# A change to a kernel

A Trainium2 kernel in raw Bass. Each change is traced through the code before it is run; then its result is given, and at the end why.

## The inputs

The reference program's inputs, by name, type and shape:

~~~text
L0_attn_x: float32 [16, 256, 128]
L0_attn_qkv_w: float32 [128, 384]
L0_attn_qkv_b: float32 [384]
L0_attn_out_w: float32 [128, 128]
L0_attn_out_b: float32 [128]
L0_attn_g_attn: float32 [128]
L0_attn_b_attn: float32 [128]
L0_attn_g1: float32 [128]
L0_attn_b1: float32 [128]
L0_attn_g2: float32 [128]
L0_attn_b2: float32 [128]
L0_attn_w_ctx: float32 [128, 128]
L0_attn_w_x: float32 [128, 128]
L0_attn_b_inl: float32 [128]
L0_attn_ff_w1: float32 [128, 512]
L0_attn_ff_b1: float32 [512]
L0_attn_ff_w2: float32 [512, 128]
L0_attn_ff_b2: float32 [128]
L0_ffn_up: float32 [8, 256, 128]
L0_ffn_gate: float32 [8, 256, 128]
L0_ffn_down: float32 [8, 128, 256]
L0_ffn_router: float32 [8, 128]
L0_ffn_w_up_s: float32 [256, 128]
L0_ffn_w_gate_s: float32 [256, 128]
L0_ffn_w_down_s: float32 [128, 256]
L0_c: float32 [16, 128]
L0_wmod: float32 [128, 768]
L1_attn_Wp: float32 [128, 40]
L1_attn_bp: float32 [40]
L1_attn_Wv: float32 [128, 128]
L1_attn_Wo: float32 [128, 128]
L1_ffn_router_w: float32 [128, 8]
L1_ffn_up_w: float32 [7, 128, 512]
L1_ffn_gate_w: float32 [7, 128, 512]
L1_ffn_down_w: float32 [7, 512, 128]
L1_ffn_shared_up_w: float32 [128, 512]
L1_ffn_shared_gate_w: float32 [128, 512]
L1_ffn_shared_down_w: float32 [512, 128]
L1_c: float32 [16, 128]
L1_wmod: float32 [128, 768]
~~~

## The kernel

This version passes the check below. Parts that the changes do not touch are left out, as marked.

~~~python
import concourse.bass as bass
from concourse import mybir
from contextlib import ExitStack
FP32 = mybir.dt.float32
BF16 = mybir.dt.bfloat16
ALU = mybir.AluOpType
ACT = mybir.ActivationFunctionType
AX_X = mybir.AxisListType.X
P = 128
BATCH, SEQ, D = 16, 256, 128
TOK = BATCH * SEQ
CH = 512
NCH = TOK // CH
BPC = CH // SEQ
HEADS0, HD0 = 16, 8
# ... lines 16 to 29 left out
def adaln_kernel(nc, a):
    ctx = ExitStack()
    with ctx:
        def sb(name, shape, dt=FP32):
            return ctx.enter_context(nc.sbuf_tensor(name, shape, dt))
        def sem(name):
            return ctx.enter_context(nc.semaphore(name))
# ... lines 37 to 42 left out
        ident = sb("ident", [P, P])
        identb = sb("identb", [P, P], BF16)
        center = sb("center", [P, P])
        meanm = sb("meanm", [P, P])
        maskqk = sb("maskqk", [P, P], BF16)
        above = sb("above", [P, SEQ])
        maskkq = sb("maskkq", [P, P], BF16)
        qmask = sb("qmask", [P, 4])
        prefix = sb("prefix", [P, P])
        before = sb("before", [P, P])
        ones = sb("ones", [P, P])
        rank = sb("rank", [P, 8])
        upto = sb("upto", [P, 8, 8])
        tile_starts = sb("tile_starts", [P, 40])
        tile_ids = sb("tile_ids", [P, 40])
        beforeb = sb("beforeb", [P, P], BF16)
        onesb = sb("onesb", [P, P], BF16)
# ... lines 60 to 66 stand in the diff
        w1 = sb("w1", [P, FF])
# ... lines 68 to 74 stand in the diff
        mod = sb("mod", [P, 2, 6, BATCH])
        gsg = sb("gsg", [P, 4, BATCH])
        gab = sb("gab", [P, 4, BATCH])
        g1s = sb("g1s", [P, 2])
        wpv = sb("wpv", [P, HEADS1 * DEPTH + D])
        bp = sb("bp", [P, 2, HEADS1 * DEPTH])
        wo1 = sb("wo1", [P, 2, D])
        region = sb("region", [P, 2 * (E0 + 1) * HID0])
        VAW = 2 * HEADS0 * 32 + 32
        va1 = region[:, 0:8 * HEADS1 * 32].rearrange("p (a n h c) -> p a n h c", a=4, n=2, c=32)
        up0 = region[:, 0:(E0 + 1) * HID0].rearrange("p (e h) -> p e h", e=E0 + 1)
        gate0 = region[:, (E0 + 1) * HID0:].rearrange("p (e h) -> p e h", e=E0 + 1)
        down0 = sb("down0", [P, E0 + 1, HID0 // P, D])
        rw0 = sb("rw0", [P, 8])
        up1 = H[:, 0:(E1 + 1) * HID1].rearrange("p (e h) -> p e h", e=E1 + 1)
        gate1 = ATT[:, 0:(E1 + 1) * HID1].rearrange("p (e h) -> p e h", e=E1 + 1)
        down1 = XS[:, 0:(E1 + 1) * HID1].rearrange("p (e j d) -> p e j d", e=E1 + 1, d=D)
        rw1 = sb("rw1", [P, 8])
        sqb = sb("sqb", [P, 4, CH])
        rsb = sb("rsb", [P, 4, CH])
        xnb = sb("xnb", [P, 4, CH])
# ... lines 96 to 98 left out
        mx = sb("mx", [P, 2, 2, 4, 4])
# ... lines 100 to 104 left out
        av, rec, ao = sqb[:, 0, :], rsb[:, 0, :], xnb[:, 0, :]
# ... lines 106 to 124 left out
        pos = sb("pos", [P, TILES], mybir.dt.int32)
        eid = sb("eid", [P, 40], mybir.dt.int32)
        padded = sb("padded", [P, 16], mybir.dt.int32)
        slot_in = sb("slot_in", [P, RING, ROW])
        slot_out = xnb[:, 2:4, :].rearrange("p a (b d) -> p (a b) d", d=D)
        rows = [H[:, :].rearrange("p (t c) -> p t c", c=ROW), region[:, 0:TILES * ROW].rearrange("p (t c) -> p t c", c=ROW)]
        sorted_rows = [nc.dram_tensor(f"sorted_rows{l}", (SLOTS * P, ROW), FP32) for l in range(2)]
        token_rows = [nc.dram_tensor(f"token_rows{l}", (TOK + SLOTS * P, D), FP32) for l in range(2)]
        PS = ctx.enter_context(nc.psum_tensor("PS", [P, 8, CH], FP32))
        C_QB, C_KB, C_OUTB, C_GA, C_BA, C_G1, C_B1, C_G2, C_B2, C_INL, C_FB2 = range(11)
        def col(n):
            return cols[:, n:n + 1]
        ld_s, ld_a, ld_b, ld_m0, ld_l1, ld_m1 = [sem(f"ld_{n}") for n in ("s", "a", "b", "m0", "l1", "m1")]
        ld_c = [sem(f"ld_c{l}") for l in range(2)]
        credit = sem("credit")
        mod_silu, mod_ps, mod_step = sem("mod_silu"), sem("mod_ps"), sem("mod_step")
        ln_cen, ln_sq, ln_var, ln_lv, ln_rs, ln_xn, ln_out = [sem("ln_" + n) for n in ("cen", "sq", "var", "lv", "rs", "xn", "out")]
# ... lines 142 to 149 stand in the diff
            sem("b_" + n) for n in ("zv", "z", "va", "ez", "lv", "logits", "lf", "w", "lw", "st")]
        b_s, b_p, b_cut, b_av, b_cp, b_sh, b_inv, b_on, b_pj, b_x = [
            sem("b_" + n) for n in ("s", "p", "cut", "av", "cp", "sh", "inv", "on", "pj", "x")]
        RS = [{n: sem(f"r{l}_{n}") for n in (
            "xt", "logits", "s_gate", "onehot", "counts", "step", "pos",
            "dispatched", "s_up", "s_silu", "s_hidden", "s_sum", "s_x",
            "back", "x")} for l in range(2)]
        slot_sems = {n: sem("r_" + n) for n in ("xt_even", "xt_odd", "eid", "xk", "xf", "gate", "up", "wgate", "wup", "silu", "hidden", "down", "y")}
        r_load, r_sent = [sem(f"r_load{n}") for n in range(RING)], [sem(f"r_sent{n}") for n in range(RING)]
        for l in range(2):
            RS[l].update(slot_sems, load=r_load, sent=r_sent)
        chunk_in = [sem(f"chunk_in{n}") for n in range(NCH)]
        r_fill, r_fix = sem("r_fill"), sem("r_fix")
        st_out = sem("st_out")
        va_ones, wo_zero = sem("va_ones"), sem("wo_zero")
        block = ctx.enter_context(nc.Block())
        LN_AT = (0, 1, 2, 3), (4, 5)
        LN_AT3 = (0, 1, 2), (4, 5)
        LN_AT_U = (6, 7, 4), (5,)
        LATE_AT = (2, 3)
        AHEAD = 4
        XT = (3, 7)
        A_PST, A_PSO, A_PSM = 3, 6, 7
        A_UNITS = 8 * BATCH
        A_LAG = 11
        A_STEPS = 8 * (BATCH + 2)
        F_H, F_Y = 6, 7
        def u_bank(q):
            return 4 + (q % 4 if q < 4 * STEPS else q % 2)
# ... lines 179 to 186 stand in the diff
        B_PSO, B_PSX = 6, 7
        ZV = HEADS1 * DEPTH + D
# ... lines 189 to 195 stand in the diff
        LOADS_AT = [[(n - r + RING - 1) // RING for r in range(RING)] for n in SLOTS_AT]
        def of_slot(l, k):
            return 16 * (l * LOADS_AT[0][k % RING] + k // RING + 1)
        @block.sync
        def _(sp):
            def tokens(k):
                s = slice(k * CH, (k + 1) * CH)
                sp.dma_start(X[:, s], a["xT"][:, s]).then_inc(chunk_in[k], 16)
            sp.dma_start(center[:, :], a["center"]).then_inc(ld_s, 16)
            tokens(0)
            sp.dma_start(meanm[:, :], a["meanm"]).then_inc(ld_s, 16)
            tokens(1)
            sp.dma_start(cT[:, :, :], a["cT"]).then_inc(ld_c[0], 16)
            sp.dma_start(wmod[:, 0, :], a["wmod"][:, 0, :]).then_inc(ld_c[0], 16)
            for k in range(2, NCH):
# ... lines 211 to 224 stand in the diff
                             (rank, a["rank"]), (before, a["before"]), (ones, a["ones"]), (upto, a["upto"]),
                             (tile_starts, a["tile_starts"]), (tile_ids, a["tile_ids"]), (token_ids, a["token_ids"])):
                sp.dma_start(dst[...], src).then_inc(ld_m0, 16)
            for dst, src in ((wpv[:, 0:HEADS1 * DEPTH], a["wp"]), (wpv[:, HEADS1 * DEPTH:], a["wv1"]), (bp[:, :, :], a["bp"]),
                             (prefix[:, :], a["prefix"])):
                sp.dma_start(dst, src).then_inc(ld_l1, 16)
            sp.wait_ge(wo_zero, 1)
            for head in range(HEADS1):
                p = 32 * (head % 4)
                sp.dma_start(wo1[p:p + HD1, head // 4, :], a["wo1"][head * HD1:(head + 1) * HD1, :]).then_inc(ld_l1, 16)
            sp.dma_start(rw1[:, :], a["rw1"]).then_inc(ld_m1, 16)
# ... lines 236 to 247 stand in the diff
            sp.wait_ge(i_h, NCH)
            for dst, src in ((gate1, a["gate1"]), (down1, a["down1"])):
                sp.dma_start(dst, src).then_inc(ld_m1, 16)
            def tiles(l):
                q = RS[l]
                sp.wait_ge(q["dispatched"], 16 * TILES)
                for k in range(SLOTS_AT[l]):
                    r = k % RING
                    if k >= RING:
                        sp.wait_ge(q["xk"], l * SLOTS + k - RING + 1)
                        sp.wait_ge(q["y"], l * SLOTS + k - RING + 1)
                        sp.wait_ge(q["sent"][r], of_slot(l, k - RING))
                    sp.dma_start(slot_in[:, r, :], sorted_rows[l][k * P:(k + 1) * P, :]).then_inc(q["load"][r], 16)
            def returned(l):
                q = RS[l]
                sp.wait_ge(q["s_x"], NCH - 1)
                for r in range(RING):
                    sp.wait_ge(q["sent"][r], 16 * sum(n[r] for n in LOADS_AT[:l + 1]))
                for n in range(NCH):
                    if n == NCH - 1:
                        sp.wait_ge(q["s_up"], NCH * MOE[l]["NH"])
                    sp.dma_start(N[:, n * CH:(n + 1) * CH].rearrange("p (n d) -> p n d", d=D),
                                 token_rows[l][n * CH:(n + 1) * CH, :].rearrange("(n p) d -> p n d", p=P)
                                 ).then_inc(chunk_in[n], 16)
            tiles(0)
            sp.dma_start(up1, a["up1"]).then_inc(ld_m1, 16)
# ... lines 274 to 276 left out
            for t in range(NCH):
                sp.wait_ge(RS[1]["x"], t + 1)
                sp.dma_start(a["out"][:, t * CH:(t + 1) * CH], X[:, t * CH:(t + 1) * CH]).then_inc(st_out, 16)
            sp.wait_ge(st_out, 16 * NCH)
        @block.tensor
        def _(pe):
            def ln(call, src, ready=None, between=None, at=LN_AT, first=0, last=NCH):
                def centre(k):
# ... lines 285 to 287 left out
                    nc.tensor.matmul(PS[:, at[0][k % len(at[0])], :], center[:, :], src[:, k * CH:(k + 1) * CH],
# ... lines 289 to 312 left out
               lambda k: modulation(0) if k == 0 else modulation(1) if k == 6 else None)
            def idle(n, bank, width=CH):
                for _ in range(n):
                    nc.tensor.matmul(PS[:, bank, 0:width], center[:, :], wmod[:, 0, 0:width], start=True, stop=True)
            def project_qk(b):
                if b:
                    pe.wait_ge(a_va, b)
                pe.wait_ge(ln_out, LNO + 9 + b // BPC)
                x = N[:, b * SEQ:(b + 1) * SEQ]
                nc.tensor.matmul(PS[:, A_PSM, 0:SEQ], wqkv[:, 0:D], x, start=True, stop=True)
                nc.tensor.matmul(PS[:, A_PSM, SEQ:2 * SEQ], wqkv[:, D:2 * D], x, start=True, stop=True).then_inc(a_qkps, 1)
            def first_batch(k):
                if k == 4:
                    pe.wait_ge(ld_a, LD_A)
                    project_qk(0)
            ln(LN_ATTN, H, lambda k: pe.wait_ge(ln_out, LNO + k + 1), first_batch)
            def project_v(b):
                if b:
                    pe.wait_ge(a_m, b)
                else:
                    pe.wait_ge(a_k, 1)
                for n in range(2):
                    m = nc.tensor.matmul(PS[:, A_PSM, n * D:(n + 1) * D], N[:, b * SEQ + n * P:b * SEQ + (n + 1) * P],
                                         wqkv[:, 2 * D:3 * D], start=True, stop=True)
                m.then_inc(a_vps, 1)
            def transpose_maxima(b):
                pe.wait_ge(a_sp, b + 1)
                if b >= 3:
                    pe.wait_ge(a_att, b - 2)
                else:
                    pe.wait_ge(a_k, b + 2)
                for n, block in enumerate((0, 1, 1)):
                    m = nc.tensor.matmul(PS[:, A_PSM, n * P:(n + 1) * P], mxs[:, block, :], identb[:, :],
                                         start=True, stop=True)
                m.then_inc(a_mt, 1)
            def out_project(b):
                pe.wait_ge(a_on, b + 1)
                if b + 4 < BATCH:
                    pe.wait_ge(a_k, b + 5)
                elif b == BATCH - 4:
                    pe.wait_ge(a_va, BATCH)
                elif b == BATCH - 3:
                    pe.wait_ge(a_m, BATCH)
# ... lines 356 to 364 stand in the diff
                r = slice(32 * j, 32 * j + 32)
                if low:
                    nc.tensor.matmul(PS[:, bank, SEQ:SEQ + P], qm[r, b % 3, g, 0:P], kf[r, b % 3, 0:P],
                                     start=True, stop=True).then_inc(a_s, 1)
                else:
                    if t < 2:
                        pe.wait_ge(ln_xn, 8 * LN_ATTN + 10 + t)
                    if 2 * t + n >= 3:
                        pe.wait_ge(a_mx, 2 * t + n - 2)
                    nc.tensor.matmul(PS[:, bank, 0:SEQ], qm[r, b % 3, g, P:SEQ], kf[r, b % 3, :], start=True, stop=True)
            def minus_maxima(v):
                b, g, pair = v // 8, v % 8 // 2, (2 * (v % 2), 2 * (v % 2) + 1)
                if v == 0:
                    pe.wait_ge(mod_step, 11)
                    pe.wait_ge(ln_xn, 8 * LN_ATTN + 12)
                if v % 8 == 0:
# ... lines 381 to 387 left out
                b, g = v // 8, v % 8 // 2
                for n in range(2):
                    j, bank = 2 * (v % 2) + n, A_PST + (2 * v + n) % 3
                    r = slice(32 * j, 32 * j + 32)
                    if high:
                        m = nc.tensor.matmul(PS[:, bank, SEQ:SEQ + P], kf[r, b % 3, P:SEQ], qm[r, b % 3, g, P:SEQ],
                                             start=False, stop=True, skip_group_check=True)
                    else:
                        m = nc.tensor.matmul(PS[:, bank, 0:SEQ], kf[r, b % 3, 0:P], qm[r, b % 3, g, :],
                                             start=False, stop=True, skip_group_check=True)
                if high:
                    m.then_inc(a_t, 1)
            def weigh(w):
                b, g = w // 4, w % 4
                pe.wait_ge(a_cut, 2 * w + 2)
                if g == 0:
# ... lines 404 to 413 stand in the diff
                m.then_inc(a_av, 1)
            idle(1, A_PSO)
            for t in range(A_STEPS):
                b, u, v = t // 8, t % 8, t - A_LAG
                rows_on, keys_on = t < A_UNITS, 0 <= v < A_UNITS
                if u % 2 == 0 and b < BATCH:
                    pe.wait_ge(a_q, 4 * b + u // 2 + 1)
                if keys_on:
                    minus_maxima(v)
                if rows_on:
                    row_scores(t, 0, False)
                if keys_on:
                    key_scores(v, False)
                if rows_on:
                    row_scores(t, 1, False)
                    row_scores(t, 0, True)
                    row_scores(t, 1, True)
                if keys_on:
                    key_scores(v, True)
                if v < 0:
# ... lines 434 to 439 stand in the diff
                    idle(3, 0)
                if u == 1 and 1 <= b <= BATCH:
                    transpose_maxima(b - 1)
                if u == 3 and b < BATCH:
                    project_v(b)
                if u == 5 and b + 1 < BATCH:
                    project_qk(b + 1)
                if t in OUT_STEPS:
                    out_project(OUT_STEPS[t])
            idle(1, 0)
            pe.wait_ge(a_h, BATCH)
            ln(LN_G1, H)
            pe.wait_ge(ld_b, 80)
            pe.wait_ge(i_w, 1)
            def pull(q):
                half, n, k = q // (4 * STEPS), q // 4 % STEPS, q % 4
                s = slice((4 * half + k) * CH, (4 * half + k + 1) * CH)
                if n == 0:
                    if half:
                        pe.wait_ge(i_u, q - 3)
                    else:
                        pe.wait_ge(ln_out, LNO + 8 * LN_G1 + k + 1)
# ... lines 462 to 471 left out
            def widen(j):
# ... lines 473 to 479 left out
                nc.tensor.matmul(PS[:, F_H, :], w1[:, j % 4 * P:(j % 4 + 1) * P], N[:, t * CH:(t + 1) * CH],
# ... lines 481 to 497 left out
            for t in range(NCH // 2, NCH):
                pe.wait_ge(ln_out, LNO + 8 * LN_G2 + t + 1)
                for j in range(FF // P):
# ... lines 501 to 503 left out
                    nc.tensor.matmul(PS[:, j, :], w1[:, j * P:(j + 1) * P], N[:, t * CH:(t + 1) * CH],
# ... lines 505 to 511 left out
            def moe(c):
# ... lines 513 to 515 left out
                def logits(k):
                    pe.wait_ge(ln_out, LNO + 8 * c["ln"] + k + 1)
                    for n in range(4):
                        m = nc.tensor.matmul(PS[:, 6, (4 * k + n) * 8:(4 * k + n + 1) * 8],
                                             N[:, k * CH + n * P:k * CH + (n + 1) * P], c["rw"][:, :], start=True, stop=True)
                    if k == NCH - 1:
                        m.then_inc(q["logits"], 1)
                def turn_rows(k):
                    if k >= 2:
                        pe.wait_ge(q["xt_odd" if k % 2 else "xt_even"], l * NCH // 2 + k // 2)
                    for n in range(4):
                        m = nc.tensor.transpose(PS[:, XT[k % 2], n * P:(n + 1) * P], N[:, k * CH + n * P:k * CH + (n + 1) * P],
# ... lines 528 to 538 left out
                def shared_in(j):
                    x = N[:, j // NH * CH:(j // NH + 1) * CH]
# ... lines 541 to 622 left out
            def turn_back(l, k):
# ... lines 624 to 627 left out
                for n in range(4):
                    m = nc.tensor.transpose(PS[:, 6 + k % 2, n * P:(n + 1) * P], N[:, k * CH + n * P:k * CH + (n + 1) * P],
                                            ident[:, :])
                m.then_inc(q["back"], 1)
            pe.wait_ge(ld_m0, LD_M0)
# ... lines 633 to 644 left out
            pe.wait_ge(va_ones, 7)
# ... lines 646 to 737 left out
        def _(act):
# ... lines 739 to 746 left out
            def ln(call, between=None, at=LN_AT, late=False, first=0, last=NCH, ahead=None):
# ... lines 748 to 754 left out
                for k in range(first, last):
                    t = 8 * call + k
                    act.wait_ge(ln_var, t + 1)
                    nc.scalar.activation(rsb[:, k % 4, :], PS[:, at[1][k % len(at[1])], :], ACT.Ln, bias=EPS).then_inc(ln_lv, 1)
                    if k + 2 < last and not late:
                        square(k + 2)
                    act.wait_ge(ln_lv, t + 3)
                    nc.scalar.activation(rsb[:, k % 4, :], rsb[:, k % 4, :], ACT.Exp, scale=-0.5).then_inc(ln_rs, 1)
                    if k + 2 < last and late:
                        square(k + 2)
                    if between:
                        between(k)
            nc.scalar.preload_act_table_set(LN_EXP)
            ln(LN_MODA0, ahead=exp_c)
            def take_qk(b):
                act.wait_ge(a_qkps, b + 1)
                if b >= 2:
                    act.wait_ge(a_q, 4 * (b - 1))
                if b >= 3:
                    act.wait_ge(a_t, 8 * (b - 2))
                nc.scalar.activation(qs[:, b % 2, :], PS[:, A_PSM, 0:SEQ], ACT.Identity, bias=col(C_QB))
# ... lines 776 to 781 stand in the diff
                    act.wait_ge(a_t, 8 * (b - 1))
                nc.scalar.activation(mrow[:, b % 2, :], PS[:, A_PSM, 0:3 * P], ACT.Copy).then_inc(a_m, 1)
            def exps(v):
                w, j = v // 2, 2 * (v % 2)
                act.wait_ge(a_t, v + 1)
                if w >= 2:
                    act.wait_ge(a_av, w - 1)
                for n in range(2):
                    nc.scalar.activation(pw[:, w % 2, j + n, :], PS[:, A_PST + (2 * v + n) % 3, 0:3 * P],
                                         ACT.Exp).then_inc(a_p, 1)
            def keep_weighed(b):
                act.wait_ge(a_av, 4 * b + 4)
                if b:
# ... lines 795 to 811 stand in the diff
                    exps(v)
                if u == 1 and 1 <= b <= BATCH:
# ... lines 814 to 819 stand in the diff
                    take_qk(b + 1)
                if t in OUT_STEPS:
                    add_bias(OUT_STEPS[t])
            ln(LN_G1)
            def bend(q):
                act.wait_ge(i_p, q + 1)
                if 4 <= q < 4 * STEPS:
                    act.wait_ge(i_v, q - 3)
                elif q >= 4 * STEPS + 2:
                    act.wait_ge(i_v, q - 1)
                elif q == 4 * STEPS:
                    act.wait_ge(ln_xn, 8 * LN_G2 + 7)
                nc.scalar.activation(PS[:, u_bank(q), :], PS[:, q % 4, :], ACT.Tanh, bias=col(C_INL)).then_inc(i_u, 1)
            def gelu(j, bank):
                act.wait_ge(f_h, j + 1)
                if j % 4 == 0:
                    act.wait_ge(f_y, j // 4 + 1)
                nc.scalar.activation(sqb[:, j % 4, :], PS[:, bank, :], ACT.Gelu, bias=b1c[:, j % 4:j % 4 + 1]).then_inc(f_g, 1)
# ... lines 838 to 851 left out
            def moe(c):
                NH, HID, l, q = c["NH"], c["HID"], c["l"], RS[c["l"]]
                def keep_rows(k):
                    act.wait_ge(q["xt"], k + 1)
                    nc.scalar.activation(rows[l][:, 4 * k:4 * k + 4, 0:D], PS[:, XT[1], :].rearrange("p (n d) -> p n d", d=D),
                                         ACT.Copy).then_inc(q["xt_odd"], 1)
# ... lines 858 to 875 left out
                def weight(k):
# ... lines 877 to 880 left out
                    nc.scalar.activation(slot_out[:, k % OUTS, :], PS[:, 6, 0:D], ACT.Copy,
# ... lines 882 to 885 left out
                def fetch_gate(k, e):
                    nc.scalar.activation(wgate[:, k % 2, 0:HID], gate_f[:, bass.ds(e, HID)], ACT.Copy).then_inc(q["wgate"], 1)
# ... lines 888 to 909 left out
            def copy_sums(b):
                act.wait_ge(b_w, b + 1)
                nc.scalar.activation(lw[:, b % 2, :, :].rearrange("p g t -> p (g t)"), PS[:, 5, :], ACT.Copy).then_inc(b_lw, 1)
# ... lines 913 to 917 left out
            def keep_weighed1(b):
# ... lines 919 to 921 left out
                nc.scalar.activation(av1[:, b % 2, :], PS[:, B_PSO, :], ACT.Copy).then_inc(b_cp, 1)
# ... lines 923 to 946 left out
        def _(dve):
# ... lines 948 to 954 left out
            def silu_c():
                dve.wait_ge(ld_c[0], 32)
                dve.wait_ge(mod_silu, 1)
                nc.vector.tensor_scalar(sc[:, :, :], sc[:, :, :], 1.0, None, ALU.add).then_inc(mod_silu, 1)
# ... lines 959 to 961 left out
                nc.vector.tensor_tensor(sc[:, :, :], sc[:, :, :], cT[:, :, :], ALU.mult).then_inc(mod_silu, 1)
            def modulate(l):
# ... lines 964 to 968 left out
                for n, m in ((0, 2), (1, 5)):
                    nc.vector.tensor_scalar(gsg[:, 2 * l + n, :], mod[:, l, m, :], 0.0, 2.0, ALU.is_ge, ALU.mult)
                    nc.vector.scalar_tensor_tensor(out=gab[:, 2 * l + n, :], in0=mod[:, l, m, :], scalar=-1.0,
                                                   in1=mod[:, l, m, :], op0=ALU.mult, op1=ALU.max)
                for m in (1, 4):
                    last = nc.vector.tensor_scalar(mod[:, l, m, :], mod[:, l, m, :], 1.0, None, ALU.add)
# ... lines 975 to 978 left out
                nc.vector.tensor_scalar(gsg[:, g, :], gsg[:, g, :], -1.0, None, ALU.add).then_inc(mod_step, 1)
                dve.wait_ge(mod_step, steps + 3)
                nc.vector.tensor_tensor(gab[:, g, :], gsg[:, g, :], gab[:, g, :], ALU.mult).then_inc(mod_step, 1)
                dve.wait_ge(mod_step, steps + 4)
            def ln(call, dst, scale, shift, ahead=None, between=None, at=LN_AT, first=0, last=NCH, settle=True):
                def settle_chunk(k):
                    dve.wait_ge(ln_xn, 8 * call + k + 5)
                    if scale.shape[1] == 1:
                        m = nc.vector.tensor_scalar(dst[:, k * CH:(k + 1) * CH], xnb[:, k % 4, :], scale, shift,
                                                    ALU.mult, ALU.add)
                    else:
                        for b in range(BPC):
                            n = k * BPC + b
                            m = nc.vector.tensor_scalar(dst[:, n * SEQ:(n + 1) * SEQ], xnb[:, k % 4, b * SEQ:(b + 1) * SEQ],
                                                        scale[:, n:n + 1], shift[:, n:n + 1], ALU.mult, ALU.add)
                    m.then_inc(ln_out, 1)
                for k in range(first, last):
# ... lines 996 to 1000 left out
                    nc.vector.tensor_tensor(xnb[:, k % 4, :], PS[:, at[0][k % len(at[0])], :], rsb[:, k % 4, :],
                                            ALU.mult).then_inc(ln_xn, 1)
# ... lines 1003 to 1011 left out
            dve.wait_ge(ld_a, LD_A)
            nc.vector.memset(above[:, 0:P], 0.0).then_inc(mod_step, 1)
            nc.vector.tensor_copy(above[:, P:SEQ], maskqk[:, :]).then_inc(mod_step, 1)
            nc.vector.tensor_scalar(selb[:, :, :], qmask[:, :].rearrange("p (g o) -> p g o", o=1).to_broadcast([P, 4, P]),
                                    0.0, -1.0, ALU.is_gt, ALU.mult).then_inc(mod_step, 1)
            ln(LN_ATTN, N, col(C_GA), col(C_BA))
            def maxima(t):
                g = t % 8 // 2
                for n in range(2):
                    if n and t % 8 == 0 and t:
                        last_part(t // 8 - 1)
                    dve.wait_ge(a_s, 2 * t + n + 1)
                    j, x = 2 * (t % 2) + n, PS[:, (2 * t + n) % 3, :]
                    nc.vector.tensor_tensor_reduce(x[:, 0:SEQ], x[:, 0:SEQ], above[:, :], 1.0, -3e38, ALU.add, ALU.max,
                                                   mx[:, t // 8 % 2, 1, j, g:g + 1])
                    nc.vector.tensor_tensor_reduce(x[:, SEQ:SEQ + P], x[:, SEQ:SEQ + P], above[:, P:SEQ], 1.0, -3e38,
                                                   ALU.add, ALU.max, mx[:, t // 8 % 2, 0, j, g:g + 1]).then_inc(a_mx, 1)
            parts = mxs[:, :, :].rearrange("p n (j g s) -> p n j g s", j=4, s=HD0)
            def split_maxima(b):
# ... lines 1031 to 1037 stand in the diff
                                        ALU.subtract).then_inc(a_st, 1)
            def last_part(b):
# ... lines 1040 to 1058 stand in the diff
                    dve.wait_ge(a_pj, b)
                nc.vector.tensor_tensor(ao[:, :], av[:, :], rec[:, :], ALU.mult).then_inc(a_on, 1)
            dve.wait_ge(va_ones, 6)
            dve.wait_ge(mod_step, 10)
            for t in range(A_STEPS):
# ... lines 1064 to 1071 stand in the diff
                    last_part(BATCH - 1)
                if t in NORM_STEPS:
                    normalise(NORM_STEPS[t])
                if u == 7 and b < BATCH:
                    split_maxima(b)
            dve.wait_ge(ld_b, 80)
            nc.vector.tensor_scalar(wxs[:, :], wx[:, :], DT * DT, None, ALU.mult).then_inc(i_w, 1)
            nc.vector.tensor_scalar(g1s[:, :], cols[:, C_G1:C_B1 + 1], 1.0 / (DT * DT), None, ALU.mult).then_inc(i_w, 1)
            dve.wait_ge(i_w, 2)
            ln(LN_G1, XS, g1s[:, 0:1], g1s[:, 1:2])
            def step_of(q):
                return q // (4 * STEPS), q // 4 % STEPS, q % 4
            def drive(q):
                half, n, k = step_of(q)
                s = slice((4 * half + k) * CH, (4 * half + k + 1) * CH)
                dve.wait_ge(i_u, q + 1)
                if n:
                    dve.wait_ge(i_x, q - 3)
                m = nc.vector.scalar_tensor_tensor(out=PS[:, u_bank(q), :] if n else V[:, s], in0=XS[:, s], scalar=-DT * DT,
                                                   in1=PS[:, u_bank(q), :], op0=ALU.mult, op1=ALU.add)
                m.then_inc(i_d if n else i_v, 1)
            def velocity(q):
                half, n, k = step_of(q)
                s = slice((4 * half + k) * CH, (4 * half + k + 1) * CH)
                if n:
                    dve.wait_ge(i_d, half * 4 * (STEPS - 1) + 4 * (n - 1) + k + 1)
                    nc.vector.scalar_tensor_tensor(out=V[:, s], in0=V[:, s], scalar=1.0 - DT, in1=PS[:, u_bank(q), :],
                                                   op0=ALU.mult, op1=ALU.add).then_inc(i_v, 1)
            def settle(c):
                s = slice(c * CH, (c + 1) * CH)
                dve.wait_ge(i_x, c // 4 * 4 * STEPS + 4 * (STEPS - 1) + c % 4 + 1)
                nc.vector.scalar_tensor_tensor(out=H[:, s], in0=XS[:, s], scalar=DT * DT, in1=H[:, s],
                                               op0=ALU.mult, op1=ALU.add).then_inc(i_h, 1)
            def feed(t, bank):
                s = slice(t * CH, (t + 1) * CH)
                dve.wait_ge(f_y, t + 2)
                nc.vector.scalar_tensor_tensor(out=H[:, s], in0=PS[:, bank, :], scalar=col(C_FB2), in1=H[:, s],
                                               op0=ALU.add, op1=ALU.add).then_inc(f_hy, 1)
                dve.wait_ge(f_hy, t + 3)
                for n in range(t * BPC, (t + 1) * BPC):
                    s = slice(n * SEQ, (n + 1) * SEQ)
                    last = nc.vector.scalar_tensor_tensor(out=X[:, s], in0=H[:, s], scalar=gab[:, 0, n:n + 1], in1=X[:, s],
                                                          op0=ALU.mult, op1=ALU.add)
# ... lines 1115 to 1123 left out
            ln(LN_G2, N, col(C_G2), col(C_B2), at=LN_AT_U, last=NCH // 2)
# ... lines 1125 to 1137 left out
            ln(LN_G2, N, col(C_G2), col(C_B2), first=NCH // 2)
            for t in range(NCH // 2, NCH):
                feed(t, 4 + t % 2)
            def gated(l, n, ps):
                return nc.vector.scalar_tensor_tensor(out=X[:, n * SEQ:(n + 1) * SEQ], in0=ps,
                                                      scalar=gab[:, 2 * l + 1, n:n + 1], in1=X[:, n * SEQ:(n + 1) * SEQ],
                                                      op0=ALU.mult, op1=ALU.add)
            def moe(c):
# ... lines 1146 to 1156 left out
                def shared_next(n):
                    for j in range(todo[0], min(todo[0] + n, NCH * NH)):
                        dve.wait_ge(q["s_silu"], j + 3)
                        dve.wait_ge(q["s_up"], j + 1)
                        nc.vector.tensor_tensor(rsb[:, j % 2, :], sqb[:, j % 2, :], PS[:, 2 + j % 2, :],
                                                ALU.mult).then_inc(q["s_hidden"], 1)
# ... lines 1163 to 1184 left out
                link(nc.vector.scalar_tensor_tensor(out=cand, in0=less, scalar=0.0,
                                                    in1=over(rank[:, :].rearrange("p (o e) -> p o e", o=1), T8),
                                                    op0=ALU.is_equal, op1=ALU.mult))
# ... lines 1188 to 1191 left out
                if l:
# ... lines 1193 to 1195 left out
                    link(nc.vector.tensor_scalar(weight, onehot[:, :, 7], -ALPHA, ALPHA, ALU.mult, ALU.add))
                    dve.wait_ge(q["xt_odd"], (l + 1) * NCH // 2)
                    link(nc.vector.tensor_tensor(rows[l][:, :, D + 1], weight, invert, ALU.mult))
# ... lines 1199 to 1208 left out
                link(nc.vector.tensor_tensor_scan(runs_flat, keep[:, :, :].rearrange("p e t -> p (e t)"), PS[:, 7, 0:256], 0.0, ALU.mult, ALU.add))
                if l:
                    shared_next(1)
                link(nc.vector.tensor_scalar(padded[:, 0:8], runs[:, :, TILES - 1], float(P - 1), None, ALU.add))
                link(nc.vector.tensor_scalar(padded[:, 8:16], padded[:, 0:8], -P, None, ALU.bitwise_and))
                link(nc.vector.tensor_copy(starts, padded[:, 8:16]))
                link(nc.vector.tensor_tensor_scan(ends, keep[:, 0, 1:9], starts, 0.0, ALU.mult, ALU.add))
# ... lines 1216 to 1218 left out
                link(nc.vector.tensor_tensor(place, runs.rearrange("p e t -> p t e"), rest, ALU.add))
                link(nc.vector.tensor_tensor(place, place, over(base.rearrange("p (o f) -> p o f", o=1), T8), ALU.add))
                link(nc.vector.tensor_tensor(place, place, onehot, ALU.mult))
# ... lines 1222 to 1229 left out
                nc.vector.tensor_scalar(eid[:, :], small[:, 0, :], float(c["cap"]), float(HID), ALU.min,
                                        ALU.mult).then_inc(q["eid"], 1)
# ... lines 1232 to 1234 left out
                def gate_hidden(k):
# ... lines 1236 to 1240 left out
                    nc.vector.tensor_tensor(rsb[:, b, 0:HID], sqb[:, b, 0:HID], PS[:, 2 + b, 0:HID],
                                            ALU.mult).then_inc(q["hidden"], 1)
# ... lines 1243 to 1272 left out
            dve.wait_ge(ld_m0, LD_M0)
# ... lines 1274 to 1285 left out
            def values1(b):
                dve.wait_ge(b_zv, b + 1)
                zv = PS[:, 4, 0:2 * ZV].rearrange("p (n z) -> p n z", n=2)
                nc.vector.tensor_tensor(zb[:, :].rearrange("p (n z) -> p n z", n=2), zv[:, :, 0:HEADS1 * DEPTH], bp[:, :, :], ALU.add).then_inc(b_z, 1)
# ... lines 1290 to 1293 left out
            def leaves(b):
                dve.wait_ge(b_ez, b + 1)
                L = b * 6
                nc.vector.tensor_scalar(ez[:, :], ez[:, :], 1.0, None, ALU.add).then_inc(b_st, 1)
# ... lines 1298 to 1301 left out
                nc.vector.tensor_scalar(pq[:, :, :, 1:2], pq[:, :, :, 0:1], -1.0, 1.0, ALU.mult, ALU.add).then_inc(b_st, 1)
                for d in range(2, DEPTH + 1):
# ... lines 1304 to 1307 left out
                    last = nc.vector.tensor_tensor(levels[d][:, :, :].rearrange("p h (m o) -> p h m o", o=2),
                                                   up.to_broadcast([P, 2 * HEADS1, m, 2]),
                                                   step.to_broadcast([P, 2 * HEADS1, m, 2]), ALU.mult)
# ... lines 1311 to 1314 left out
            def spread_sums1(b):
# ... lines 1316 to 1318 left out
                nc.vector.stream_shuffle(rec1[:, b % 2, :], av1[:, b % 2, :], [16 + p % 16 for p in range(32)]).then_inc(b_sh, 1)
            def normalise1(b):
# ... lines 1321 to 1323 left out
                nc.vector.tensor_tensor(ao1[:, :], av1[:, b % 2, :], rec1[:, b % 2, :], ALU.mult).then_inc(b_on, 1)
            def residual1(b):
                dve.wait_ge(b_pj, b + 1)
                s = slice(b * SEQ, (b + 1) * SEQ)
                nc.vector.scalar_tensor_tensor(out=X[:, s], in0=PS[:, B_PSX, 0:SEQ], scalar=gab[:, 2, b:b + 1],
                                               in1=X[:, s], op0=ALU.mult, op1=ALU.add).then_inc(b_x, 1)
# ... lines 1330 to 1359 left out
        def _(pool):
# ... lines 1361 to 1368 left out
            def mask_queries(b, g):
                pool.wait_ge(a_k, b + 1)
                if b >= 3:
                    pool.wait_ge(a_t, 8 * (b - 2))
                nc.gpsimd.tensor_scalar(qm[:, b % 3, g, :], qs[:, b % 2, :], qmask[:, g:g + 1], None, ALU.mult).then_inc(a_q, 1)
            def residual(b):
                pool.wait_ge(a_att, b + 1)
                s = slice(b * SEQ, (b + 1) * SEQ)
                nc.gpsimd.tensor_tensor(H[:, s], H[:, s], ATT[:, s], ALU.add).then_inc(a_h, 1)
# ... lines 1378 to 1386 left out
            nc.gpsimd.memset(wout[:, :, :], 0.0).then_inc(va_ones, 1)
            nc.gpsimd.memset(region[:, 0:3 * VAW], 0.0).then_inc(va_ones, 1)
            nc.gpsimd.memset(mxs[:, :, :], 0.0).then_inc(va_ones, 1)
            pool.wait_ge(va_ones, 3)
            for n in range(3):
                nc.gpsimd.memset(region[:, n * VAW:n * VAW + 2 * HEADS0 * 32].rearrange("p (k c) -> p k c", c=32)[:, :, 24:32],
                                 1.0).then_inc(va_ones, 1)
# ... lines 1394 to 1406 left out
            for q in range(STEPS * NCH):
                c = 4 * (q // (4 * STEPS)) + q % 4
                s = slice(c * CH, (c + 1) * CH)
                pool.wait_ge(i_v, q + 1)
                nc.gpsimd.tensor_tensor(XS[:, s], XS[:, s], V[:, s], ALU.add).then_inc(i_x, 1)
# ... lines 1412 to 1429 left out
            nc.gpsimd.memset(va1[:, :, :, :, HD1:], 1.0).then_inc(va_ones, 1)
            pool.wait_ge(mod_step, 8)
            for n in range(BATCH):
                pool.wait_ge(ln_xn, 8 * LN_MODA1 + n // BPC + 5)
                m = nc.gpsimd.tensor_scalar(N[:, n * SEQ:(n + 1) * SEQ], xnb[:, n // BPC % 4, n % BPC * SEQ:(n % BPC + 1) * SEQ],
                                            mod[:, 1, 1, n:n + 1], mod[:, 1, 0, n:n + 1], ALU.mult, ALU.add)
# ... lines 1436 to 1440 left out
def kernel(**inputs):
# ... lines 1442 to 1463 left out
    arr["qmask"] = np.where((np.arange(P)[:, None] % 32) // HD0 == np.arange(4)[None, :], HD0 ** -0.5, 0.0).astype(f)
    arr["vb"] = np.broadcast_to(qb[2], (P, 2, D))
    arr["wqkv"] = g["L0_attn_qkv_w"]
    arr["wout"] = g["L0_attn_out_w"]
# ... lines 1468 to 1511 left out
~~~

## The check

Each version is built for the chip and then run in the instruction-level simulator with its race detector on. The run must end, and the outputs must be finite and agree with the reference within bounds. A version can fail by a data race, a semaphore race, a deadlock, NaN or inf, wrong values, a read of memory that it has not written, or a refusal by the build. The simulator fills memory that was never written with NaN and refuses most reads of bytes that still belong to an earlier tile. The race detector takes semaphore waits and drains, with what follows from them, as order. Queue order serves between TensorE's matmuls and transposes, except in the row-tile case below; on another engine it does not order a compute instruction's write after an earlier compute instruction's read, whatever the distance. It also counts as data races, when nothing orders them, two engines on one PSUM bank and 32-partition quadrant, reads included; two matmuls from different row tiles of one tiling mode into one bank and quadrant; and two Pool instructions in which different Q7 cores both read or both write the same 16 partitions, the cores being counted from each operand's start partition. A wait on an engine's compute instruction covers its earlier compute instructions. Most reads of SBUF or PSUM bytes last written under another tensor's name are refused, padding included.

## Change 1, to the kernel above

~~~diff
--- before.py
+++ after.py
@@ -60,7 +60,8 @@
         keep = sb("keep", [P, 8, TILES])
         token_ids = sb("token_ids", [P, TILES], mybir.dt.int32)
         wqkv = sb("wqkv", [P, 3 * D])
-        wout = sb("wout", [P, 2, D])
+        wout = sb("wout", [P, 2, D + 1])
+        outb = sb("outb", [P, 1])
         wctx = sb("wctx", [P, D])
         wx = sb("wx", [P, D])
         wxs = sb("wxs", [P, D])
@@ -68,7 +69,6 @@
         w2 = sb("w2", [P, FF // P, D])
         cols = sb("cols", [P, 16])
         b1c = sb("b1c", [P, FF // P])
-        vb = sb("vb", [P, 2, D])
         cT = sb("cT", [P, 2, BATCH])
         sc = sb("sc", [P, 2, BATCH])
         wmod = sb("wmod", [P, 2, 6 * D])
@@ -142,8 +142,7 @@
         a_qkps, a_k, a_q, a_vps, a_va = [sem("a_" + n) for n in ("qkps", "k", "q", "vps", "va")]
         a_s, a_mx, a_st, a_sp, a_mt, a_m = [sem("a_" + n) for n in ("s", "mx", "st", "sp", "mt", "m")]
         a_t, a_p, a_cut, a_av, a_cp, a_sh = [sem("a_" + n) for n in ("t", "p", "cut", "av", "cp", "sh")]
-        a_moved = [sem(f"a_moved{n}") for n in range(2)]
-        a_inv, a_on, a_pj, a_att, a_h = [sem("a_" + n) for n in ("inv", "on", "pj", "att", "h")]
+        a_ob, a_inv, a_on, a_pj, a_att, a_h = [sem("a_" + n) for n in ("ob", "inv", "on", "pj", "att", "h")]
         i_p, i_u, i_d, i_v, i_x, i_h, i_w = [sem("i_" + n) for n in ("p", "u", "d", "v", "x", "h", "w")]
         f_h, f_g, f_y, f_hy, f_x = [sem("f_" + n) for n in ("h", "g", "y", "hy", "x")]
         b_zv, b_z, b_va, b_ez, b_lv, b_lt, b_lf, b_w, b_lw, b_st = [
@@ -179,8 +178,7 @@
         NORM_STEPS = {8 * (b + 3) + 2 if b < BATCH - 2 else 8 * (b + 2) + 6: b for b in range(BATCH)}
         OUT_STEPS = {8 * (b + 3) + 7 if b < BATCH - 3 else 8 * (b + 3) + 3 if b < BATCH - 2 else 8 * (b + 2) + 7: b
                      for b in range(BATCH)}
-        SPREAD_BY_DMA = BATCH - 2
-        SPREAD_STEPS = {8 * (b + 2) + 5: b for b in range(SPREAD_BY_DMA, BATCH)}
+        SPREAD_STEPS = {8 * (b + 2) + (6 if b < BATCH - 2 else 5): b for b in range(BATCH)}
         INVERT_STEPS = {8 * (b + 3) if b < BATCH - 2 else 8 * (b + 2) + 5: b for b in range(BATCH)}
         RESIDUAL_STEPS = {8 * (b + 4) + 2 if b < BATCH - 3 else 8 * (b + 3) + (5 if b < BATCH - 2 else 1): b
                           for b in range(BATCH - 1)}
@@ -189,7 +187,7 @@
         LN_EXP = "natural_log_exp_and_others"
         LN_MODA0, LN_ATTN, LN_G1, LN_G2, LN_MODB0, LN_MODA1, LN_MODB1 = range(7)
         LNO = 4
-        LD_A, LD_M0 = (7 + HEADS0) * 16, 11 * 16
+        LD_A, LD_M0 = (6 + 2 * HEADS0) * 16, 11 * 16
         LD_L1 = (4 + HEADS1) * 16
         MOE = [dict(l=0, E=E0, NH=HID0 // P, HID=HID0, up=up0, gate=gate0, down=down0, rw=rw0, cap=E0 - 1, ln=LN_MODB0),
                dict(l=1, E=E1, NH=HID1 // P, HID=HID1, up=up1, gate=gate1, down=down1, rw=rw1, cap=E1 - 1, ln=LN_MODB1)]
@@ -211,14 +209,16 @@
                 tokens(k)
             sp.dma_start(wmod[:, 1, :], a["wmod"][:, 1, :]).then_inc(ld_c[1], 16)
             sp.dma_start(cols[:, :], a["cols"]).then_inc(ld_c[1], 16)
-            for dst, src in ((wqkv, a["wqkv"]), (vb, a["vb"]), (qmask, a["qmask"]),
+            for dst, src in ((wqkv, a["wqkv"]), (qmask, a["qmask"]),
                              (ident, a["ident"]), (identb, a["identb"]), (maskqk, a["maskqk"]),
                              (maskkq, a["maskkq"])):
                 sp.dma_start(dst[...], src).then_inc(ld_a, 16)
             sp.wait_ge(va_ones, 1)
             for head in range(HEADS0):
-                p = 32 * (head // 4) + HD0 * (head % 2)
-                sp.dma_start(wout[p:p + HD0, head % 4 // 2, :], a["wout"][head * HD0:(head + 1) * HD0, :]).then_inc(ld_a, 16)
+                p = 32 * (head // 4) + 16 * (head % 2)
+                sp.dma_start(wout[p:p + HD0, head % 4 // 2, 0:D], a["wout"][head * HD0:(head + 1) * HD0, :]).then_inc(ld_a, 16)
+                sp.dma_start(wout[p:p + HD0, head % 4 // 2, D:], a["vb"][0, 0, head * HD0:(head + 1) * HD0].rearrange("(s o) -> s o", o=1)
+                             ).then_inc(ld_a, 16)
             for dst, src in ((wctx, a["wctx"]), (wx, a["wx"]), (w1, a["w1"]), (w2, a["w2"]), (b1c, a["b1c"])):
                 sp.dma_start(dst[...], src).then_inc(ld_b, 16)
             for dst, src in ((down0, a["down0"]), (rw0, a["rw0"]),
@@ -236,12 +236,6 @@
             for l in range(2):
                 sp.dma_start(sorted_rows[l][:, :], a["empty_rows"]).then_inc(r_fill, 16)
             sp.dma_start(token_rows[1][0:TOK, :], a["empty_rows"][0:TOK, 0:D]).then_inc(r_fill, 16)
-            for b in range(SPREAD_BY_DMA):
-                sp.wait_ge(a_cp, b + 1)
-                if b:
-                    sp.wait_ge(a_on, b)
-                for j in range(4):
-                    sp.dma_start(rec[32 * j:32 * j + 16, :], av[32 * j + 16:32 * j + 32, :]).then_inc(a_moved[b % 2], 16)
             sp.wait_ge(a_av, 4 * BATCH)
             for dst, src in ((up0, a["up0"]), (gate0, a["gate0"])):
                 sp.dma_start(dst, src).then_inc(ld_m0, 16)
@@ -356,9 +350,13 @@
                 else:
                     pe.wait_ge(a_att, b)
                 for c in range(2):
-                    m = nc.tensor.matmul(PS[:, A_PSM, SEQ:2 * SEQ], wout[:, c, :], ao[:, c * SEQ:(c + 1) * SEQ],
+                    m = nc.tensor.matmul(PS[:, A_PSM, SEQ:2 * SEQ], wout[:, c, 0:D], ao[:, c * SEQ:(c + 1) * SEQ],
                                          start=(c == 0), stop=(c == 1))
                 m.then_inc(a_pj, 1)
+            def project_bias():
+                for c in range(2):
+                    m = nc.tensor.matmul(PS[:, A_PSO, CH - 1:CH], wout[:, c, 0:D], wout[:, c, D:], start=(c == 0), stop=(c == 1))
+                m.then_inc(a_ob, 1)
             def row_scores(t, n, low):
                 b, g = t // 8, t % 8 // 2
                 j, bank = 2 * (t % 2) + n, (2 * t + n) % 3
@@ -404,10 +402,12 @@
                     pe.wait_ge(a_va, b + 1)
                     if b:
                         pe.wait_ge(a_cp, b)
+                    else:
+                        pe.wait_ge(a_ob, 2)
                 c = SEQ * (g // 2)
                 for k in range(2):
                     for j in range(4):
-                        o = b % 3 * VAW + (HEADS0 * k + 4 * j + g) * 32 + HD0 - HD0 * (g % 2)
+                        o = b % 3 * VAW + (HEADS0 * k + 4 * j + g) * 32 + 16 - 16 * (g % 2)
                         m = nc.tensor.matmul(PS[32 * j:32 * j + 32, A_PSO, c + P * k:c + SEQ], region[:, o:o + 32],
                                              pw[:, w % 2, j, SEQ * k:SEQ + P * k], start=(g == 0 and k == 0), stop=True,
                                              skip_group_check=True, tile_position=(0, 32 * j))
@@ -434,6 +434,7 @@
                     idle(1, A_PSO, SEQ)
                 if t == 0:
                     idle(2, A_PSO)
+                    project_bias()
                 if v % 2 == 1 and 0 <= v // 2 - 1 < 4 * BATCH:
                     weigh(v // 2 - 1)
                 if t == A_STEPS - 1:
@@ -776,6 +777,7 @@
                 nc.scalar.activation(kf[:, b % 3, :], PS[:, A_PSM, SEQ:2 * SEQ], ACT.Identity, bias=col(C_KB)).then_inc(a_k, 1)
             ln(LN_ATTN, lambda k: take_qk(0) if k == 5 else None)
             act.wait_ge(ld_a, LD_A)
+            act.wait_ge(va_ones, 6)
             def copy_maxima(b):
                 act.wait_ge(a_mt, b + 1)
                 if b >= 2:
@@ -795,17 +797,25 @@
                     act.wait_ge(a_on, b)
                 nc.scalar.activation(av[:, :], PS[:, A_PSO, :], ACT.Copy).then_inc(a_cp, 1)
             def invert_sums(b):
-                if b < SPREAD_BY_DMA:
-                    act.wait_ge(a_moved[b % 2], 64 * (b // 2 + 1))
-                else:
-                    act.wait_ge(a_sh, b - SPREAD_BY_DMA + 1)
+                act.wait_ge(a_sh, b + 1)
                 nc.scalar.activation(rec[:, :], rec[:, :], ACT.Ln).then_inc(a_inv, 1)
                 act.wait_ge(a_inv, 2 * b + 1)
                 nc.scalar.activation(rec[:, :], rec[:, :], ACT.Exp, scale=-1.0).then_inc(a_inv, 1)
+            def take_bias():
+                act.wait_ge(a_ob, 1)
+                nc.scalar.activation(outb[:, :], PS[:, A_PSO, CH - 1:CH], ACT.Identity, bias=col(C_OUTB)).then_inc(a_ob, 1)
+            def values(b):
+                o = b % 3 * VAW
+                act.wait_ge(a_vps, b + 1)
+                if b >= 3:
+                    act.wait_ge(a_av, 4 * (b - 2))
+                nc.scalar.activation(region[:, o:o + 2 * HEADS0 * 32].rearrange("p (k c) -> p k c", c=32)[:, :, 16:24],
+                                     PS[:, A_PSM, 0:2 * D].rearrange("p (k d) -> p k d", d=HD0), ACT.Copy).then_inc(a_va, 1)
             def add_bias(b):
+                act.wait_ge(a_ob, 2)
                 act.wait_ge(a_pj, b + 1)
                 nc.scalar.activation(ATT[:, b * SEQ:(b + 1) * SEQ], PS[:, A_PSM, SEQ:2 * SEQ], ACT.Identity,
-                                     bias=col(C_OUTB)).then_inc(a_att, 1)
+                                     bias=outb[:, :]).then_inc(a_att, 1)
             for t in range(A_STEPS):
                 b, u, v = t // 8, t % 8, t - A_LAG
                 if 0 <= v < A_UNITS:
@@ -814,6 +824,10 @@
                     copy_maxima(b - 1)
                 if t in INVERT_STEPS:
                     invert_sums(INVERT_STEPS[t])
+                if t == 2:
+                    take_bias()
+                if u == 4 and b < BATCH:
+                    values(b)
                 if u == 4 and b >= 2:
                     keep_weighed(b - 2)
                 if u == 5 and b + 1 < BATCH:
@@ -1031,7 +1045,7 @@
                 dve.wait_ge(a_mx, 16 * b + 16)
                 if b:
                     dve.wait_ge(a_mt, b)
-                nc.vector.tensor_copy(parts[:, :, :, :, 0], mx[:, b % 2, :, :, :]).then_inc(a_st, 1)
+                nc.vector.tensor_scalar(parts[:, :, :, :, 0], mx[:, b % 2, :, :, :], 1.0, None, ALU.mult).then_inc(a_st, 1)
                 dve.wait_ge(a_st, 3 * b + 1)
                 nc.vector.tensor_tensor(mxr[:, :, :, :], mx[:, b % 2, :, :, :], parts[:, :, :, :, 0], ALU.subtract).then_inc(a_st, 1)
                 nc.vector.tensor_tensor(parts[:, :, :, :, 1], mx[:, b % 2, :, :, :], parts[:, :, :, :, 0],
@@ -1040,19 +1054,11 @@
                 dve.wait_ge(a_st, 3 * b + 3)
                 nc.vector.tensor_tensor(parts[:, :, :, :, 2], mxr[:, :, :, :], parts[:, :, :, :, 1],
                                         ALU.subtract).then_inc(a_sp, 1)
-            def values(b):
-                o = b % 3 * VAW
-                dve.wait_ge(a_vps, b + 1)
-                if b >= 3:
-                    dve.wait_ge(a_av, 4 * (b - 2))
-                nc.vector.tensor_tensor(region[:, o:o + 2 * HEADS0 * 32].rearrange("p (k c) -> p k c", c=32)[:, :, HD0:2 * HD0],
-                                        PS[:, A_PSM, 0:2 * D].rearrange("p (k d) -> p k d", d=HD0),
-                                        vb[:, :, :].rearrange("p n (h d) -> p (n h) d", d=HD0), ALU.add).then_inc(a_va, 1)
             def spread_sums(b):
                 dve.wait_ge(a_cp, b + 1)
                 if b:
                     dve.wait_ge(a_on, b)
-                nc.vector.stream_shuffle(rec[:, :], av[:, :], [16 + p % 16 for p in range(32)]).then_inc(a_sh, 1)
+                nc.vector.stream_shuffle(rec[:, :], av[:, :], [16 * (p // 16) + 8 + p % 8 for p in range(32)]).then_inc(a_sh, 1)
             def normalise(b):
                 dve.wait_ge(a_inv, 2 * b + 2)
                 if b:
@@ -1064,8 +1070,6 @@
                 b, u = t // 8, t % 8
                 if t in SPREAD_STEPS:
                     spread_sums(SPREAD_STEPS[t])
-                if u == 4 and b < BATCH:
-                    values(b)
                 if t < A_UNITS:
                     maxima(t)
                 if t == A_UNITS:
~~~

### Trace

1. Hunks in order.
- Allocation: `wout` grows to `[P, 2, D + 1]`, `outb` `[P, 1]` is new, `vb` (1024 bytes per partition) goes.
- Semaphores: `a_moved` goes, `a_ob` comes.
- `SPREAD_STEPS` now covers all 16 batches; `SPREAD_BY_DMA` goes.
- `LD_A` becomes `(6 + 2 * HEADS0) * 16`.
- SP loads: `vb` load dropped, `wout` rows at `32 * (head // 4) + 16 * (head % 2)`, plus one column `D` load per head from `a["vb"]`.
- SP: the spread-by-DMA loop is gone.
- PE: `out_project` slices `0:D`; new `project_bias` writes `PS[:, A_PSO, CH - 1:CH]`, bank 6; `weigh(0)` waits `a_ob` 2; window offset is 16 instead of `HD0`; the call stands at `t == 0`.
- ACT: waits `va_ones` 6; `invert_sums` waits `a_sh`; new `take_bias` (t = 2) and `values` (u = 4); `add_bias` uses `outb`.
- DVE: `split_maxima` copy becomes a multiply by 1.0; `values` removed; new shuffle list.

2. Space and loads. SBUF shrinks by about 1 KiB per partition, so space closes. Does `LD_A` match? The first loop has wqkv, qmask, ident, identb, maskqk and maskkq, which is 6; the heads give 2 × 16 = 32; 38 × 16 = 608 equals the constant. The `memset(wout[:, :, :], 0.0)` covers column D too, and SP waits `va_ones` 1 before the head loads. So rows 8 to 15 and 24 to 31 of each quadrant are zero, not NaN.

3. Is the bias source well formed? `a["vb"][0, 0, head*8:(head+1)*8]` gives 8 values, viewed `[8, 1]`, against destination `wout[p:p+8, c, D:]`, also `[8, 1]`. Shapes agree, and only dim 0 steps partitions.

4. Value layout. Each head owns 32 columns: zeros in 0:16, values in 16:24, ones in 24:32. For even g the window starts at 16: output rows 0-7 hold values, 8-15 sums, and 16-31 come from the next head's zero columns. For odd g it starts at 0: rows 0-15 are zero, 16-23 values, 24-31 sums. The last head, 31, reads up to 31·32 + 16 + 32 = 1040, below VAW = 1056, and the tail was zeroed. `wout` rows: head 4j+g goes to 32j + 16(g%2), block g//2; this agrees with c = SEQ·(g//2). Sum rows normalise to 1 and meet zero weights.

5. Shuffle. Entry p is 16(p//16) + 8 + p%8: rows 0-15 fetch 8-15, rows 16-31 fetch 24-31. Every row of `rec` is rewritten with a positive sum, so Ln meets no zero. The bias moved through the output projection equals Woutᵀ·vb, since the softmax weights sum to one. Arithmetic is sound.

6. Does removing the SP loop lose an order that was needed? SP next waits `a_av` 4·BATCH before loading `up0` into `region`. The ACT writes of `region` reach PE by `a_va`, then SP by `a_av`. That holds.

7. `values` on ACT. For b = 0 it waits `a_vps` 1 and, earlier, `va_ones` 6, which orders it after the Pool memsets. For b = 3 it waits `a_av` 4: w = 3 is weighed at v = 9, t = 20, before t = 28. For b = 15, `a_av` 52: w = 51 at v = 105, t = 116, before t = 124. PE's `project_v(b)` at u = 3 precedes ACT's u = 4, and `project_qk(b + 1)` at u = 5 waits `a_va`. No cycle shows. `A_PSM` reads stay guarded: `project_qk` waits for `a_va` before it overwrites.

8. Spread timing. `spread_sums(0)` at t = 22 waits `a_cp` 1 from `keep_weighed(0)` at ACT t = 20. `spread_sums(13)` at t = 126 needs normalise(12) at t = 122. `spread_sums(15)` at t = 141 needs `a_on` 15, normalise(14) at t = 134. `invert_sums(15)` at t = 141 waits `a_sh` 16 from that step. It closes.

9. `a_ob`. PE brings it to 1, ACT waits 1 and then brings it to 2; `weigh(0)` and `add_bias` wait 2. The two increments are chained, so a semaphore race is excluded. `outb` is read only after 2, so the same-engine read is covered as well.

10. Now bank 6. `take_bias` reads `PS[:, A_PSO, CH - 1:CH]` after `a_ob >= 1`. Which PE instructions write bank 6 after `project_bias`? The context line in the PE loop is `if v < 0: idle(1, A_PSO, SEQ)`, with v = t − 11, so it runs for t = 0 to 10. At t = 0 it precedes `project_bias`. At t = 1 it issues `matmul(PS[:, 6, 0:256], center, ...)`, 128 output partitions, hence all four quadrants. Column 511 is not overwritten, so the value survives; bank and quadrants are nevertheless those that ACT reads. The Trainium skill's PSUM page says that a ScalarE read and a TensorE write in one bank and quadrant collide even at disjoint columns.

11. Does any wait put the t = 1 idle after `take_bias`? PE waits between them:
- At t = 1, `row_scores` waits `ln_xn`, from DVE, and `a_mx` 2t + n − 2, that is 1 from n = 1; u is odd, so no `a_q` wait.
- `a_mx` comes from DVE `maxima`, which waits only `a_s` from PE in these steps. DVE has no ACT wait in the printed loop this early (spread first at t = 22).
- At t = 2 and 4, `a_q` 2 and 3 come from Pool `mask_queries(0, g)`, which wait `a_k` 1, made by `take_qk(0)` before the ACT loop and thus before `take_bias`.
- At t = 3, `project_v(0)` waits `a_k` 1, equally early.
- At t = 5, `project_qk(1)` waits `a_va` 1, made by ACT `values(0)` at t = 4, after `take_bias`. This is the first edge from ACT past `take_bias` back to PE, but the idle of t = 5 is issued before it.
- `weigh(0)`'s wait on `a_ob` 2 comes at v = 3, t = 14.

So the idles of t = 1 to 5 are ordered neither before the read (`a_ob` 1 covers only up to `project_bias`) nor after it.

12. The reverse direction: could ACT be held until those idles end? The ACT loop at t = 0, 1, 2 has no `exps`, no copy and no invert; `take_bias` waits only `a_ob` 1. Nothing holds it.

13. Remaining hunks. The tensor_scalar by 1.0 keeps operands and semaphore. `outb[:, :]` is a legal `[P, 1]` bias, and the `project_bias` operands are fp32 SBUF into PSUM with start on c = 0. `ACT.Identity` from PSUM to SBUF is legal.

14. Weighing. Layout, counts and semaphores hold. The failing access is the ACT read of bank 6 in `take_bias` against the filler matmuls `idle(1, A_PSO, SEQ)` at t = 1 to 5, all quadrants, with no wait between. Lack of order does not depend on timing, so the detector should report it on every schedule, before any value is compared. The forecast is a data race in the form of a PSUM bank conflict.

Verdict before the run: it fails with a data race (chance of passing: 4 in 100).

### Result

The version failed with a data race.

~~~text
PsumBankConflict: PSUM bank conflict (core 0): PE WRITE(PS) and the earlier Activation READ(PS) both use PSUM bank 6, partitions 0-31, and nothing orders them: the earlier instruction is Activation instruction #52 and engine PE is only synchronized with Activation instructions through #51.
Prior Instruction I-8656 : ACT Activation wait:S[a_ob]>=1 out=[dt.float32@outb_set:[[1, 128], [1, 1]]] in=[dt.float32@PS_set+3583:[[4096, 128], [1, 1]], dt.float32@cols_set+2:[[16, 128], [1, 1]], 1, 0] func=ActivationFunctionType.Identity  update:S[a_ob]++1
Current Instruction I-582 :  PE Matmult out=[dt.float32@PS_set+3072:[[4096, 128], [1, 256]]] in=[dt.float32@wmod_set:[[1536, 128], [1, 256]], dt.float32@center_set:[[128, 128], [1, 128]]] start_tensor_calc=True stop_tensor_calc=True tile_size=(128, 128) tile_position=(0, 0) 
~~~

## Trying a fix

Trace steps 10 to 12 found it. Activation #52 is `take_bias`, the read at PS+3583, bank 6 column 511; PE's I-582, the write at PS+3072, is `idle(1, A_PSO, SEQ)`, unordered behind #51. PE must wait `a_ob` 2 before its first bank 6 filler after `project_bias`.

~~~diff
--- before.py
+++ after.py
@@ -431,4 +431,6 @@
                 if keys_on:
                     key_scores(v, True)
+                if t == 1:
+                    pe.wait_ge(a_ob, 2)
                 if v < 0:
                     idle(1, A_PSO, SEQ)
~~~

The wait puts every filler from t = 1 on after the bank 6 read; those before `project_bias` are already ordered by `a_ob` 1. ACT reaches `take_bias` needing only `a_ob` 1, `ld_a`, `va_ones` 6 and its earlier normalisation work, so no cycle appears. No count changes. The risk is a second fault in the moved `values` or in left-out lines that leaned on the removed DVE or SP waits; the printed orders look closed. Chance of passing: 84 in 100.

The patched version passed the check.

The run confirms that `pe.wait_ge(a_ob, 2)` at t = 1 cures the fault; the patched version was not run on a chip. It gives up the overlap of the t = 1 filler and later TensorE work with `take_bias`. Moving `project_bias` to t = 11 and `take_bias` to t = 12 would be another place, untried. The forecast's "needing only" leaves out `act.wait_ge(a_qkps, b + 1)` in `take_qk(0)`.

## Why change 1 failed

The rule comes from the check: accesses of two engines to one PSUM bank and quadrant need an order, whatever their columns.

The filler stood in the passing kernel, where the printed ACT loop first read bank 6 in `keep_weighed(0)`, at t = 20 and behind `a_av` 4.

A run on the chip could go wrong too: by the Trainium skill's PSUM page, such accesses at the same moment raise `PSUM_COLLISION`, even at disjoint columns, and a colliding read can return wrong data (not run).

The trace in hindsight. Step 11 decided it: it walked the TensorE waits from t = 1 to 5 and found the first edge back from `take_bias` only at `project_qk(1)`. Step 10 had supplied the bank and quadrant overlap.

Step 4 is false in one number: "The last head, 31, reads up to 31·32 + 16 + 32 = 1040". Head 31 has g = 3, so its offset is 16 − 16 = 0 and its window ends at 1024. Both lie below 1056, so its conclusion stands.

The patched version keeps the value layout, the shuffle list and `LD_A`, and passes, which bears out the conclusions of steps 2 to 5 in the simulator.

To carry over. When an added read on another engine borrows an unused column of a PSUM bank, list every later TensorE write to that bank and its quadrants, filler matmuls included, and find the wait that orders each one, before the read or after it.
